# A change to a kernel

A Trainium2 kernel in raw Bass for eight cores. Each change is traced through the code before it is run; then its result is given, and at the end why.

## The inputs

From the reference program:

~~~python
kernel_name = 'mk_conv_preact_d2_conv_nchw256_r2_b7f186'
~~~

The reference program's inputs, by name, type and shape, before any split over the cores:

~~~text
x: float32 [16, 128, 56, 56]
L0_conv_ke_w: float32 [128, 16, 3, 3]
L0_conv_ke_g: float32 [128]
L0_conv_ke_b: float32 [128]
L0_conv_em1_w: float32 [64, 128, 1, 1]
L0_conv_em1_g: float32 [64]
L0_conv_em1_b: float32 [64]
L0_conv_em2_w: float32 [144, 32, 1, 1]
L0_conv_em2_bias: float32 [144]
L0_conv_gn_g: float32 [144]
L0_conv_gn_b: float32 [144]
L0_conv_c1_w: float32 [128, 64, 1, 1]
L0_conv_c1_g: float32 [128]
L0_conv_c1_b: float32 [128]
L0_conv_bn_g: float32 [128]
L0_conv_bn_b: float32 [128]
L0_conv_se1_w: float32 [64, 128, 1, 1]
L0_conv_se1_bias: float32 [64]
L0_conv_se_g: float32 [64]
L0_conv_se_b: float32 [64]
L0_conv_se2_w: float32 [256, 64, 1, 1]
L0_conv_se2_bias: float32 [256]
L1_conv_offset_w: float32 [18, 128, 3, 3]
L1_conv_offset_b: float32 [18]
L1_conv_deform_w: float32 [128, 128, 3, 3]
L1_conv_gn_gamma: float32 [128]
L1_conv_gn_beta: float32 [128]
~~~

## The kernel

This version passes the check below. Parts that the changes do not touch are left out, as marked.

~~~python
from contextlib import ExitStack
import numpy as np
import concourse.bass as bass
from concourse import mybir
from concourse.alu_op_type import AluOpType as ALU
ACT = mybir.ActivationFunctionType
F32 = mybir.dt.float32
F32R = mybir.dt.float32r
BF16 = mybir.dt.bfloat16
I32 = mybir.dt.int32
C = 128
CORES = 8
IMAGES = 2
HW = 56
PIX = HW * HW
PADW = HW + 2
TAPS = 9
ROWS = 8
CHUNKS = HW // ROWS
CPX = ROWS * HW
EPS = 1e-5
BN_SCALE = float(np.float32(1.0) / np.sqrt(np.float32(1.0 + EPS)))
HID = 64
SP = 8
KGROUPS = C // SP
REACH = 2
WIN = 11
TSTEP = WIN - 2 * (REACH + 1)
TILES = (HW - WIN) // TSTEP + 1
EDGE = WIN - REACH - 1
# ... lines 31 to 43 stand in the diff
COLS = 3
STAGED = COLS * QUARTER
KE_GROUPS = (((0,), (1, 2), (3,), (4, 5), (6,)), ((0, 1), (2,), (3, 4), (5,), (6,)))
KE_BUFFER = ((0, 1, 0, 1, 0), (1, 0, 1, 0, 1))
FIRST_ROWS = tuple(len(groups[0]) * ROWS + 1 for groups in KE_GROUPS)
SLOW_ROWS = 2
SLOW_SRC = SLOW_ROWS * HW
# ... lines 51 to 75 left out
    at = tuple(range(n)) if last else SAMPLES_AT
    return [at.index(t)] if t in at else []
SAMPLES_AT = (0, 1, 3, 4, 6, 7)
BANDS = IMAGES * TILES
def band_of(g):
    return ORDERS[g // TILES][g % TILES]
PARTS = [[range(0, TILES)]] * (BANDS - 1) + [[range(0, TILES // 2), range(TILES // 2, TILES)]]
# ... lines 83 to 88 stand in the diff
WINDOWS_AT = (0, 3, 6)
def new_chunks(order):
    need, seen = [], set()
    for s in range(TILES):
        rows = range(START[order[s]], START[order[s]] + SIZE[order[s]])
# ... lines 94 to 97 left out
NEW_CHUNKS = [new_chunks(order) for order in ORDERS]
def ring_uses():
# ... lines 100 to 105 left out
    for s in range(1, BANDS + 1):
# ... lines 107 to 114 left out
        uses[s][TAPS] += [("sample", s - 1, k) for k in pieces_at(band_of(s - 1), TAPS, s == BANDS)]
    share(BANDS, TAPS, BANDS - 1, 1, range(TAPS))
    return uses, work
def hats_at(g, t):
# ... lines 119 to 126 stand in the diff
PAIR_FIRST, PAIR_SECOND = (1, 3), (2, 4)
PAIR_ADDED = (3, 5)
# ... lines 129 to 135 stand in the diff
        out += [("ke", n, c, row) for row in range(COLS)] + [("k", n, c), ("c1", n, c), ("v", n, c)]
    if 1 <= c <= CHUNKS:
        out += [("em1", n, c - 1), ("h", n, c - 1)]
    if c >= 2:
        out += [("em2", n, c - 2)]
# ... lines 141 to 145 left out
def work_order():
    ke = lambda n, c: [("ke", n, c, row) for row in range(COLS)] + [("k", n, c)]
    c1 = lambda n, c: [("c1", n, c), ("v", n, c)]
    em1 = lambda n, c: [("em1", n, c), ("h", n, c)]
    em2 = lambda n, c: [("em2", n, c), ("w_stats", n, c)]
# ... lines 151 to 153 left out
    for c in range(CHUNKS + 2):
        turn = part_b_pieces(0, c)
        if c == 0:
# ... lines 157 to 183 stand in the diff
    for u in range(CHUNKS * TAPS):
        c, p = divmod(u, TAPS)
# ... lines 186 to 257 left out
ORDER_PLACE = {stage: i for i, stage in enumerate(ORDER_OF_WORK)}
SMALLS = ("x_mean", "w_mean", "rows", "hidden", "logits", "x1_mean", "d_mean", "far")
SMALL = {stage: i for i, stage in enumerate(stage for stage in ORDER_OF_WORK if stage[0] in SMALLS)}
ROOTS = ("x_scale", "w_scale", "x1_scale", "d_scale")
ROOT = {stage: i for i, stage in enumerate(stage for stage in ORDER_OF_WORK if stage[0] in ROOTS)}
# ... lines 263 to 268 stand in the diff
            if latest.get(b) is not None and latest[b] not in before:
                before.append(latest[b])
            latest[b] = use
            taken[b] = len(places)
        places[use] = banks, before
# ... lines 274 to 282 left out
    step = None
    for stage, *at in ORDER_OF_WORK:
# ... lines 285 to 294 left out
        elif stage == "tap":
            n, c, p = at
            u = c * TAPS + p
            if n == 0:
                take(("tap", n, u), (1, 2, 5)[u % 3])
            else:
                take(("tap", n, u), u % 4 if step is None else side(step))
        elif stage == "off" and at[2] == 0:
# ... lines 303 to 310 stand in the diff
            for i, p, taps in CONV_WORK[step][t]:
                if taps[0] == 0:
                    held.add(ring(("conv", i, p)))
                if taps[-1] == TAPS - 1:
                    b = places["conv", i, p][0][0]
# ... lines 316 to 320 left out
BANKS = bank_uses()
class Steps:
    def __init__(self, sem, per):
        self.sem, self.per = sem, per
    def value(self, image, k):
        return image * self.per + k
def build(nc, dram):
    x_d, out_d = dram["x"], dram["out"]
    ctx = ExitStack()
    with ctx:
        def sb(name, shape, dt=F32, scope=ctx):
            return scope.enter_context(nc.sbuf_tensor(name, shape, dt))
        def sem(name, per=0):
            s = ctx.enter_context(nc.semaphore(name))
            return Steps(s, per)
# ... lines 336 to 348 left out
        off_w = sb("off_w", [C, TAPS, REP])
        def_w = sb("def_w", [C, TAPS, C])
        se1_w = sb("se1_w_sb", [C, HID])
# ... lines 352 to 358 stand in the diff
        idle = sb("idle", [C, 4])
        x_0 = sb("x_0", [C, PIX])
        x_1 = sb("x_1", [C, PIX])
        k_im = sb("k_im", [C, PIX])
# ... lines 363 to 387 left out
        far = sb("far", [C, IMAGES * rounds + 2])
# ... lines 389 to 392 left out
        with ExitStack() as early:
            stage = [sb(f"stage_{i}", [STAGED, QUARTERS, n * PADW], scope=early) for i, n in enumerate(staged_rows)]
            vp_0 = sb("vp_0", [C, PADW, PADW], scope=early)
            h_0 = sb("h_0", [C, PIX], F32R, scope=early)
# ... lines 397 to 402 stand in the diff
        xp_of = xp_0, xp
        vp_of = vp_0, vp
        h_of = h_0, h_im
        k_of = d_im, k_im
# ... lines 407 to 410 left out
        R_of = R_0, y_im[:, :].bitcast(BF16)[0:OFFK, 0:PIX]
# ... lines 412 to 417 left out
        diag = y_im[:, 2 * CPX:2 * CPX + TAPS * C].rearrange("p (t c) -> p t c", t=TAPS)
        w_full = y_im[:, 2 * CPX + TAPS * C:2 * CPX + (TAPS + 3) * C].rearrange("p (t c) -> p t c", t=3)
        slow_parts = [SLOW_CHUNKS * C, TAPS * CPX, CPX, 2 * CPX]
        slow_at = [sum(slow_parts[:i]) for i in range(len(slow_parts))]
        slow_g, slow_samp, slow_x, slow_y = (fields[:, at:at + n] for at, n in zip(slow_at, slow_parts))
# ... lines 423 to 428 stand in the diff
        small = bank[7]
        pair_in = sem("pair_in")
# ... lines 431 to 433 left out
        coords_in = sem("coords_in")
# ... lines 435 to 486 left out
        off_mid = sem("off_mid", rounds)
        off_ready = sem("off_ready", rounds)
# ... lines 489 to 498 stand in the diff
        slot_mm = sem("slot_mm")
        slot_read = sem("slot_read")
# ... lines 501 to 504 left out
        slow_in = sem("slow_in")
# ... lines 506 to 529 left out
        PROD_SLOTS = CHUNKS - len(PAIR_ADDED)
# ... lines 531 to 541 left out
        def s_tap(q):
            return s_of(q // TAPS)[:, q % TAPS].rearrange("p r w -> p (r w)")
        def group(k):
            return range(WIN_TILES * k, min(WIN_TILES * (k + 1), TILES))
        def across(tiles):
            return slice(START[tiles[0]], START[tiles[-1]] + SIZE[tiles[-1]])
# ... lines 548 to 559 stand in the diff
        N_POOL = 1 + 4 * len(PADDED)
        N_VECS = 8
        AX = mybir.AxisListType.X
        def norm_small(j):
            return gs_tmp[:, j % 2, 0:3], gs_tmp[:, j % 2, 3:4]
        def of(n, i):
            first = n % IMAGES * 4 + i
# ... lines 567 to 577 left out
        def offsets_split(engine, ops, n, i, parts, rests):
            rows = len(OFF_ROUNDS[i]) * REP
            second, third, rest = parts[0:rows, 1, i, :], parts[0:rows, 2, i, :], rests[0:rows, i, :]
            engine.wait_ge(off_rest.sem, off_rest.value(n, i + 1))
            ops.tensor_copy(second, rest).then_inc(off_mid.sem, 1)
            engine.wait_ge(off_mid.sem, off_mid.value(n, i + 1))
            ops.tensor_tensor(third, rest, second, ALU.subtract).then_inc(off_ready.sem, 1)
        block = ctx.enter_context(nc.Block())
        @block.sync
        def _(sp):
            def load_x(n):
                for i, (lo, hi) in enumerate(((0, HALF * CPX), (HALF * CPX, PIX))):
                    sp.dma_start(x_of[n][:, lo:hi], x_d[n][:, lo:hi]).then_inc(x_in[n][i].sem, 16)
            def stage_image(n):
                for g, (cs, b) in enumerate(zip(KE_GROUPS[n], KE_BUFFER[n])):
                    if g < 2:
                        sp.wait_ge(xp_ready.sem, xp_ready.value(n, g + 1))
                    if g >= 2:
                        sp.wait_ge(ke_mm.sem, ke_mm.value(n, KE_GROUPS[n][g - 2][-1] + 1))
                    elif n > 0:
                        before = max(i for i, used in enumerate(KE_BUFFER[n - 1]) if used == b)
                        sp.wait_ge(ke_mm.sem, ke_mm.value(n - 1, KE_GROUPS[n - 1][before][-1] + 1))
                    size = (len(cs) * ROWS + 2) * PADW - 2
                    for i in range(QUARTERS):
                        rows = xp_of[n][i * QUARTER:(i + 1) * QUARTER].rearrange("p h w -> p (h w)")
                        for col in range(COLS):
                            at = cs[0] * ROWS * PADW + col
                            sp.dma_start(stage[b][col * QUARTER:(col + 1) * QUARTER, i, 0:size], rows[:, at:at + size]
                                         ).then_inc(staged[g].sem, 16)
            def load_coords(n):
                sp.wait_ge(r_cleared.sem, n + 1)
                sp.dma_start(R_of[n][3 * REP:OFFK, :], dram["coords"]).then_inc(coords_in.sem, 16)
            def move_offsets(n, parts, R):
                for i, cs in enumerate(OFF_ROUNDS):
                    sp.wait_ge(off_ready.sem, off_ready.value(n, i + 1))
                    for j, c in enumerate(cs):
                        for a in range(3):
                            sp.dma_start(R[a * REP:a * REP + OFFCH, c * CPX:(c + 1) * CPX], parts[j * REP:j * REP + OFFCH, a, i, :]
                                         ).then_inc(off_moved[c].sem, 16)
            def store_out(n, d, index, ends):
                at = 0
                for end in ends:
                    sp.wait_ge(y2_ready.sem, y2_ready.value(n, end))
                    sp.dma_start(out_d[index][:, at * CPX:end * CPX], d[:, at * CPX:end * CPX]).then_inc(out_stored.sem, 16)
                    at = end
            sp.dma_start(pair_avg[:], dram["pair_avg"]).then_inc(pair_in.sem, 16)
            load_x(0)
# ... lines 625 to 634 stand in the diff
            for n in range(IMAGES):
                store_out(n, d_of[n], n, OUT_PARTS[n])
            stored = 16 * sum(len(ends) for ends in OUT_PARTS)
# ... lines 638 to 644 stand in the diff
                sp.wait_ge(out_stored.sem, stored + 16 * IMAGES)
        @block.gpsimd
        def _(pool):
            pool.memset(half_neg[:], -0.5).then_inc(pool_set.sem, 1)
            for im in PADDED:
                for edge in (0, PADW - 1):
# ... lines 651 to 656 stand in the diff
                                   ).then_inc(gn_rstd.sem, 1)
            def take_wait(i):
                pool.tensor_tensor(idle[:, i % 4:i % 4 + 1], half_neg[:], half_neg[:], ALU.mult)
            def add(n, c, j):
# ... lines 661 to 667 left out
                pool.tensor_tensor(y, y, prod(n, (c * ADDS + j) % PROD_SLOTS), ALU.add).then_inc(added.sem, 1)
            def windows(g, k):
# ... lines 670 to 677 left out
                for j in range(len(group(k))):
                    last = pool.tensor_copy(
                        win[:, w % 2, j * SRC:(j + 1) * SRC].rearrange("p (r w) -> p r w", w=WIN),
                        xp1_of[d][:, y:y + WIN, x + TSTEP * j:x + TSTEP * j + WIN])
                last.then_inc(win_copied.sem, 1)
            def clear_offsets(n):
                pool.wait_ge(x1_moments_ready.sem, n + 1)
                pool.memset(R_of[n][0:3 * REP, :], 0.0).then_inc(r_cleared.sem, 1)
            def x1_first(n, i):
                pool.wait_ge(y_scaled.sem, y_scaled.value(n, i + 1))
                pool.tensor_tensor(chunk(x_of[n], i), chunk(x_of[n], i), chunk(y_of[n], i), ALU.add).then_inc(x1_part.sem, 1)
            def final_sum(n, i, d, x):
                pool.wait_ge(d_ready.sem, d_ready.value(n, i + 1))
                pool.tensor_tensor(chunk(d, i), chunk(d, i), chunk(x, i), ALU.add).then_inc(y2_ready.sem, 1)
# ... lines 692 to 714 left out
            with pool.If(pool.value_load(flag_i[0:1, 0:1], min_val=0, max_val=C) > 0):
                for m in range(IMAGES):
                    root(m, slow_root(m), GN_X1)
                    pool.wait_ge(xp1_ready.sem, xp1_ready.value(IMAGES + m + 1, 0))
                    for k in range(SLOW_GROUPS):
# ... lines 720 to 723 left out
                        pool.tensor_copy(rows3(win[:, k % 2, 0:WIN_TILES * SLOW_SRC]),
                                         xp1[:, y:y + SLOW_ROWS * WIN_TILES, 1:1 + HW]).then_inc(slow_copied.sem, 1)
# ... lines 726 to 731 left out
        def _(act):
            act.wait_ge(pool_set.sem, N_POOL)
            nc.scalar.activation(idle[:, 0:1], half_neg[:], ACT.Relu)
            def normalise_x(n):
                act.wait_ge(xp_scale.sem, n + 1)
                for rows in (slice(0, FIRST_ROWS[n]), slice(FIRST_ROWS[n], HW)):
                    nc.scalar.activation(inner(xp_of[n])[:, rows, :], rows3(x_of[n][:])[:, rows, :], ACT.Identity,
                                         scale=rstd[:, of(n, GN_X)], bias=shift[:, of(n, 0)]
                                         ).then_inc(xp_ready.sem, 1)
            def normalise_x1(n, x, to):
                act.wait_ge(xp1_scale.sem, n + 1)
                r = slice(0, NORM_ROWS)
                nc.scalar.activation(inner(to)[:, r, :], rows3(x[:])[:, r, :], ACT.Identity,
                                     scale=rstd[:, of(n, GN_X1)], bias=shift[:, of(n, 1)]
                                     ).then_inc(xp1_ready.sem, 1)
            def k_relu(n, c):
# ... lines 748 to 753 stand in the diff
            def v_scale(n, c):
                act.wait_ge(c1_mm.sem, c1_mm.value(n, c + 1))
                nc.scalar.activation(shifted(vp_of[n], 4, c), rows3(bank[BANKS["c1", n, c][0][0]][:, 0:CPX]), ACT.Identity,
                                     scale=bns[:, 1:2], bias=vec("c1_b")).then_inc(v_ready.sem, 1)
            def h_relu(n, c):
# ... lines 759 to 764 left out
                nc.scalar.activation(h_full[:, u % 2, :], z[HID:C], ACT.Relu, scale=bns[HID:C, 2:3],
                                     bias=vec("em1_b")[HID:C]).then_inc(h_read.sem, 1)
            def y_relu(n, c):
                act.wait_ge(added.sem, added.value(n, (c + 1) * ADDS))
                nc.scalar.activation(chunk(y_of[n], c), chunk(y_of[n], c), ACT.Relu, scale=bns[:, 3:4],
                                     bias=vec("bn_b"), accum_out=sums[:, 1, n, c:c + 1]).then_inc(y_ready.sem, 1)
            def y_scale(n, i):
                if i == 0:
                    act.wait_ge(att_chain.sem, att_chain.value(n + 1, 0))
                nc.scalar.activation(chunk(y_of[n], i), chunk(y_of[n], i), ACT.Copy, scale=att[:, 0:1]).then_inc(y_scaled.sem, 1)
            def offsets_first(n, i, place, parts):
                rows = len(OFF_ROUNDS[i]) * REP
                act.wait_ge(off_mm.sem, off_mm.value(n, i + 1))
                nc.scalar.activation(parts[0:rows, 0, i, :], place[0:rows, 0:CPX], ACT.Identity,
                                     bias=vec("offset_b", rows)).then_inc(off_hi.sem, 1)
            def read_sample(i, k):
# ... lines 781 to 784 left out
                src = bank[BANKS["sample", i, k][0][0]][:, 0:nt * n]
                to = field_of(i)[:, t0:t0 + nt, :, across(tiles)]
                if len(tiles) == 1:
                    to = to.rearrange("p t r w -> p (t r) w")
                    src = src.rearrange("p (q w) -> p q w", w=SIZE[tiles[0]])
# ... lines 790 to 796 stand in the diff
                act.wait_ge(slot_mm.sem, SLOT["conv", i, p] + 1)
# ... lines 798 to 825 stand in the diff
                act.wait_ge(logit_ready.sem, n + 1)
                nc.scalar.activation(att[:, 4:6], att[:, 2:4], ACT.Exp).then_inc(exp_ready.sem, 1)
            def finish(n, i, d):
                act.wait_ge(d_scale.sem, n + 1)
                nc.scalar.activation(chunk(d, i), chunk(d, i), ACT.Relu, scale=shift[:, of(n, 2)], bias=shift[:, of(n, 3)]
# ... lines 831 to 855 left out
            with act.If(act.value_load(flag_i[0:1, 0:1], min_val=0, max_val=C) > 0):
                act.wait_ge(late_in.sem, N_LATE)
                for m in range(IMAGES):
# ... lines 859 to 861 left out
                    for c in range(CHUNKS):
                        for t in range(TAPS):
# ... lines 864 to 868 left out
                            nc.scalar.activation(slow_x[0:SLOW_SRC], slow_x[0:SLOW_SRC], ACT.Relu, scale=-1.0,
                                                 bias=1.0).then_inc(slow_hx.sem, 1)
                            for u in range(SLOW_CHUNKS):
                                if u >= 2:
                                    act.wait_ge(slow_s.sem, r * SLOW_CHUNKS + u - 1)
                                nc.scalar.activation(slow_y[0:SLOW_SRC, u % 2, :], bank[1][0:SLOW_SRC, 0:CPX], ACT.Abs,
                                                     bias=slow_bias[:, u:u + 1]).then_inc(slow_ay.sem, 1)
# ... lines 876 to 884 left out
        def _(dve):
# ... lines 886 to 1035 left out
            def x1_sum(n, i):
# ... lines 1037 to 1042 left out
                if i >= 2:
                    c = i - 2
                    dve.wait_ge(x1_ready.sem, x1_ready.value(n, c + 1))
                    last = nc.vector.bn_stats(st[:, c, :], chunk(x, c))
# ... lines 1047 to 1056 left out
            def normalise_x1(n, x, to):
                dve.wait_ge(xp1_scale.sem, n + 1)
                r = slice(NORM_ROWS, HW)
                nc.vector.tensor_scalar(inner(to)[:, r, :], rows3(x[:])[:, r, :], rstd[:, of(n, GN_X1)], shift[:, of(n, 1)],
                                        ALU.mult, ALU.add).then_inc(xp1_ready.sem, 1)
            def offsets_rest(n, i, place, parts, rests):
                rows = len(OFF_ROUNDS[i]) * REP
                dve.wait_ge(off_hi.sem, off_hi.value(n, i + 1))
                nc.vector.scalar_tensor_tensor(rests[0:rows, i, :], place[0:rows, 0:CPX], vec("offset_b", rows), parts[0:rows, 0, i, :],
                                               ALU.add, ALU.subtract).then_inc(off_rest.sem, 1)
            def offsets_reach(n, i, parts):
                rows = len(OFF_ROUNDS[i]) * REP
# ... lines 1069 to 1071 left out
            def far_most():
# ... lines 1073 to 1075 left out
                nc.vector.tensor_scalar(far[:, n + 1:n + 2], far[:, n:n + 1], float(REACH), None, ALU.is_ge
                                        ).then_inc(far_ready.sem, 1)
            def far_flag():
                i = SMALL["far",]
                dve.wait_ge(small_mm.sem, i + 1)
# ... lines 1081 to 1097 stand in the diff
                place = bank[BANKS["sources", w][0][0]]
                dve.wait_ge(win_mm.sem, w + 1)
                if g:
                    dve.wait_ge(slot_mm.sem, SLOT["sample", g - 1, last_piece(band_of(g - 1), tiles[-1])] + 1)
                nc.vector.tensor_copy(gT[:, tiles[0]:tiles[-1] + 1, :], place[0:SRC, 0:len(tiles) * C].rearrange(
                    "p (j c) -> p j c", c=C)).then_inc(win_read.sem, 1)
            def band_stats(g):
                d, s = divmod(g, TILES)
                b = band_of(g)
                dve.wait_ge(slot_read.sem, SLOT["conv", g, len(PARTS[g]) - 1] + 1)
# ... lines 1108 to 1117 stand in the diff
                    band_stats(g - 3)
                if g == BANDS and t == TAPS:
                    band_stats(g - 2)
                    band_stats(g - 1)
            def d_moments(n):
                dve.wait_ge(d_stats.sem, (n + 1) * TILES)
                moments(chain(d_chain, n), std[:], MV_D, d_moments_ready)
            def d_norm(n, i, j):
# ... lines 1126 to 1131 left out
                nc.vector.tensor_tensor(shift[:, of(n, 3)], vec("gn_beta"), tmp, ALU.subtract).then_inc(d_scale.sem, 1)
            def final_sum(n, i):
                d = d_of[n]
                dve.wait_ge(d_ready.sem, d_ready.value(n, i + 1))
                nc.vector.tensor_tensor(chunk(d, i), chunk(d, i), chunk(x_of[n], i), ALU.add).then_inc(y2_ready.sem, 1)
# ... lines 1137 to 1162 left out
            with dve.If(dve.value_load(flag_i[0:1, 0:1], min_val=0, max_val=C) > 0):
                for m in range(IMAGES):
# ... lines 1165 to 1177 left out
                    for c in range(CHUNKS):
                        for t in range(TAPS):
                            r = (m * CHUNKS + c) * TAPS + t
                            dve.wait_ge(slow_hx.sem, r + 1)
                            for u in range(SLOW_CHUNKS):
                                dve.wait_ge(slow_ay.sem, r * SLOW_CHUNKS + u + 1)
                                ay = slow_y[0:SLOW_SRC, u % 2, :]
                                nc.vector.tensor_scalar(ay, ay, 1.0, -1.0, ALU.min, ALU.add).then_inc(slow_uy.sem, 1)
# ... lines 1186 to 1192 left out
                        nc.vector.bn_stats(std[:, c, :], bank[5][:, 0:CPX]).then_inc(slow_stats.sem, 1)
# ... lines 1194 to 1197 left out
        def _(pe):
            mm = nc.tensor.matmul
            def bank_free(*use):
                for kind, *at in BANKS[use][1]:
                    if kind in SMALLS:
                        pe.wait_ge(small_read.sem, SMALL[(kind, *at)] + 1)
                    elif kind == "ke":
                        pe.wait_ge(k_ready.sem, k_ready.value(at[0], at[1] + 1))
                    elif kind == "c1":
                        pe.wait_ge(v_ready.sem, v_ready.value(at[0], at[1] + 1))
                    elif kind == "em1":
                        pe.wait_ge(h_read.sem, h_read.value(at[0], at[1] + 1))
                    elif kind == "em2":
                        pe.wait_ge(em2_read.sem, em2_read.value(at[0], at[1] + 1))
                    elif kind == "tap":
                        pe.wait_ge(prod_ready.sem, prod_ready.value(at[0], at[1] + 1))
                    elif kind == "off":
# ... lines 1215 to 1220 stand in the diff
                        pe.wait_ge(slot_read.sem, SLOT[(kind, *at)] + 1)
            def keep_clock(times, chunks=0):
# ... lines 1223 to 1226 left out
            def group_mean(kind, ready, image):
                pe.wait_ge(ready.sem, image + 1)
                mm(small[:, 0:3], pair_avg[:], mv[:, kind, :], start=True, stop=True).then_inc(small_mm.sem, 1)
            def kernel_mean(n):
                pe.wait_ge(w_moments_ready.sem, n + 1)
                mm(small[:, 0:3], gsel[:], mvw[:], start=True, stop=False)
                mm(small[:, 0:3], gsel[last_tap], mvw2, start=False, stop=True).then_inc(small_mm.sem, 1)
            def kernel_rows(n, part):
                pe.wait_ge(diag_ready.sem, diag_ready.value(n, part + 1))
                mm(small[:, 0:3 * C], ones[:], diag[:, 3 * part:3 * part + 3, :].rearrange("p t c -> p (t c)"), start=True, stop=True
                   ).then_inc(small_mm.sem, 1)
            def ke(n, c, row):
                if row == 0:
                    bank_free("ke", n, c)
                g = next(i for i, cs in enumerate(KE_GROUPS[n]) if c in cs)
                if row == 0:
                    pe.wait_ge(staged[g].sem, staged[g].value(n + 1, 0))
                top = (c - KE_GROUPS[n][g][0]) * ROWS + row
                place = bank[BANKS["ke", n, c][0][0]]
                for i in range(QUARTERS):
                    seen = stage[KE_BUFFER[n][g]][:, i, :].rearrange("p (h w) -> p h w", w=PADW)[:, top:top + ROWS, 0:HW]
                    last = mm(place[i * QUARTER:(i + 1) * QUARTER, 0:CPX], ke_w[:, i, row, :], seen,
                              start=row == 0, stop=row == COLS - 1)
                if row == COLS - 1:
                    last.then_inc(ke_mm.sem, 1)
            def c1(n, c):
                bank_free("c1", n, c)
                pe.wait_ge(xp_ready.sem, xp_ready.value(n + 1, 0))
                mm(bank[BANKS["c1", n, c][0][0]][:, 0:CPX], c1_w[:], shifted(xp_of[n], 4, c), start=True, stop=True
                   ).then_inc(c1_mm.sem, 1)
            def em1(n, c):
                bank_free("em1", n, c)
                pe.wait_ge(k_ready.sem, k_ready.value(n, c + 1))
                o = bank[BANKS["em1", n, c][0][0]][:, 0:CPX]
                mm(o, em1_w[:, 0, :], shifted(xp_of[n], 4, c), start=True, stop=False)
                mm(o, em1_w[:, 1, :], chunk(k_of[n], c), start=False, stop=True).then_inc(em1_mm.sem, 1)
            def em2(n, c):
# ... lines 1264 to 1270 left out
            def tap(n, c, p):
# ... lines 1272 to 1278 left out
                mm(place, inv_lo[:, TAP_ORDER[p], :], chunk(h_of[n], c), start=False, stop=True).then_inc(we_mm.sem, 1)
            def attention_hidden(n):
                pe.wait_ge(gap_ready.sem, n + 1)
                mm(small[0:HID, 0:1], se1_w[:], gap[:, 2:3], start=True, stop=True).then_inc(small_mm.sem, 1)
            def attention_logits(n):
                pe.wait_ge(t_ready.sem, n + 1)
                mm(small[:, 0:1], se2_w[:, 0, :], se_t[:, 1:2], start=True, stop=True)
                mm(small[:, 1:2], se2_w[:, 1, :], se_t[:, 1:2], start=True, stop=True).then_inc(small_mm.sem, 1)
            def offsets(n, i, t, x, place):
                if i == 0 and t == 0:
                    pe.wait_ge(xp1_ready.sem, xp1_ready.value(n + 1, 0))
                for j, c in enumerate(OFF_ROUNDS[i]):
                    last = mm(place[j * REP:(j + 1) * REP, 0:CPX], off_w[:, t, :], shifted(x, t, c),
                              start=t == 0, stop=t == TAPS - 1)
                if t == TAPS - 1:
                    last.then_inc(off_mm.sem, 1)
# ... lines 1295 to 1298 left out
            def samples(i, k):
# ... lines 1300 to 1304 left out
                for u, j in enumerate(tiles):
                    last = mm(bank[BANKS["sample", i, k][0][0]][:, u * n:(u + 1) * n], gT[:, j, :],
                              s_of(i)[:, t0:t0 + nt, :, across((j,))], start=True, stop=True)
                last.then_inc(slot_mm.sem, 1)
            def convolution(i, p, taps):
                cols, n = part_of(i, p)
                if taps[0] == 0:
                    bank_free("conv", i, p)
                    done = SLOT["sample", i, last_piece(band_of(i), PARTS[i][p][-1])]
                    pe.wait_ge(slot_read.sem, done + 1)
                for t in taps:
                    last = mm(bank[BANKS["conv", i, p][0][0]][:, 0:n], def_w[:, t, :], field_of(i)[:, t, :, cols],
                              start=t == 0, stop=t == TAPS - 1)
                if taps[-1] == TAPS - 1:
                    last.then_inc(slot_mm.sem, 1)
            def transposes(g, k):
                w = WIN_GROUPS * g + k
                bank_free("sources", w)
                pe.wait_ge(win_copied.sem, w + 1)
                place = bank[BANKS["sources", w][0][0]]
                for j in range(len(group(k))):
# ... lines 1326 to 1348 stand in the diff
                for share in CONV_WORK[g][t]:
                    convolution(*share)
                if g < BANDS and t in WIN_AT:
                    transposes(g, WIN_AT.index(t))
# ... lines 1353 to 1358 left out
            for stage_name, *at in ORDER_OF_WORK:
# ... lines 1360 to 1369 left out
                elif stage_name == "off":
                    n, i, t = at
                    if t == 0:
                        bank_free("off", n, i)
                    offsets(n, i, t, xp1_of[n], bank[BANKS["off", n, i][0][0]])
                elif stage_name in stages:
# ... lines 1376 to 1382 stand in the diff
                for m in range(IMAGES):
                    pe.wait_ge(small_read.sem, slow_small(m))
# ... lines 1385 to 1388 left out
                    for k in range(SLOW_GROUPS):
# ... lines 1390 to 1392 left out
                        for u in range(WIN_TILES):
                            last = nc.tensor.transpose(bank[6][0:SLOW_SRC, C * u:C * (u + 1)],
                                                       win[:, k % 2, SLOW_SRC * u:SLOW_SRC * (u + 1)], ident[:])
                        last.then_inc(slow_win.sem, 1)
                    for c in range(CHUNKS):
                        for t in range(TAPS):
                            r = (m * CHUNKS + c) * TAPS + t
                            pe.wait_ge(slow_win_read.sem, (m + 1) * SLOW_GROUPS)
# ... lines 1401 to 1407 stand in the diff
                                pe.wait_ge(slow_s.sem, r * SLOW_CHUNKS + u + 1)
                                mm(bank[4][:, 0:CPX], slow_g[:, u, :], slow_S[:, u % 2, :], start=u == 0,
                                   stop=u == SLOW_CHUNKS - 1).then_inc(slow_mm.sem, 1)
                            pe.wait_ge(slow_ev.sem, r + 1)
                        for t in range(TAPS):
                            last = mm(bank[5][:, 0:CPX], def_w[:, t, :], slow_samp[:, t, 0:CPX], start=t == 0, stop=t == TAPS - 1)
                        last.then_inc(slow_conv.sem, 1)
# ... lines 1415 to 1418 left out
def layouts(a):
# ... lines 1420 to 1425 left out
    for o in range(C):
        g = o // per
        first = g * per % QUARTER
# ... lines 1429 to 1431 left out
    em1 = np.zeros((C, 2, HID), f)
    em2 = np.zeros((HID, TAPS, KGROUPS), f)
# ... lines 1434 to 1453 left out
    given = {"offset_b": ob, "em2_bias_a": kb[:C], "em2_bias_b": kb[C:], "se2_bias0": a["se2_bias"][0::2],
             "se2_bias1": a["se2_bias"][1::2], "em1_g": np.tile(a["em1_g"], 2), "em1_b": np.tile(a["em1_b"], 2)}
# ... lines 1456 to 1463 left out
def constants():
    f = np.float32
    bf = mybir.dt.np(BF16)
# ... lines 1467 to 1477 left out
    def selection(rows, sy, sx):
        s = np.zeros((OFFK, AXES, TAPS, len(sy)), f)
        for a, src in enumerate((sy, sx)):
            for t in range(TAPS):
                for p in range(3):
                    s[p * REP + a * TAPS + t, a, t] = 1.0
# ... lines 1484 to 1491 stand in the diff
    return d
def kernel(**inputs):
# ... lines 1494 to 1502 left out
    dram = {n: nc.dram_tensor(f"in_{n}", v.shape, mybir.dt.from_np(v.dtype), kind="ExternalInput").ap()
            for n, v in shapes.items()}
    dram["out"] = nc.dram_tensor("out", (IMAGES, C, PIX), F32, kind="ExternalOutput").ap()
# ... lines 1506 to 1509 left out
~~~

## The check

Each version is built for the chip and then run in the instruction-level simulator with its race detector on. The run must end, and the outputs must be finite and agree with the reference within bounds. A version can fail by a data race, a semaphore race, a deadlock, NaN or inf, wrong values, a read of memory that it has not written, or a refusal by the build. The simulator fills memory that was never written with NaN and refuses most reads of bytes that still belong to an earlier tile.

## Change 1, to the kernel above

~~~diff
--- before.py
+++ after.py
@@ -31,13 +31,18 @@
 SRC = WIN * WIN
 START = [0] + [EDGE + TSTEP * i for i in range(TILES - 2)] + [HW - EDGE]
 SIZE = [EDGE] + [TSTEP] * (TILES - 2) + [EDGE]
-ORDERS = (list(range(TILES)), [1, 2, 0, *range(3, TILES - 2), TILES - 1, TILES - 2])
+ORDERS = ([*range(TILES - 4), TILES - 1, *range(TILES - 4, TILES - 1)], [1, 2, 0, *range(3, TILES - 2), TILES - 1, TILES - 2])
 FIELDS = 3
 AXES = 2
 OFFCH = AXES * TAPS
 REP = 32
 CROWS = 5
 OFFK = 3 * REP + CROWS
+HAT_TAPS = 5
+HAT_GROUPS = -(-TAPS // HAT_TAPS)
+HAT_ONE = HAT_TAPS * WIN
+HAT_LOW = 64
+HAT_ROWS = HAT_LOW + HAT_ONE
 OFF_ROUNDS = ((0, 1, 2, 3), (4, 5, 6))
 QUARTER = 32
 QUARTERS = C // QUARTER
@@ -83,6 +88,7 @@
 LAST_AT = (6, 7, 8)
 LAST_TAPS = TAPS // len(LAST_AT)
 STATS_AT = 1
+HATS_AT = (2, 5)
 WIN_AT = (4, 7, TAPS)
 def window_read_at(g):
     return WIN_AT if g < CHUNKS - EARLY else (5, 8, TAPS)
@@ -119,8 +125,11 @@
     if g == BANDS or t == TAPS:
         return []
     q = g * TAPS + t
-    first = [q] if q % (TILES * TAPS) == 0 else []
-    return first + ([q + 1] if (q + 1) % (TILES * TAPS) else [])
+    first = [("dist", g, a) for a in range(AXES)] + [("hats", q)] if q % (TILES * TAPS) == 0 else []
+    ahead = [("hats", q + 1)] if (q + 1) % (TILES * TAPS) else []
+    if t in HATS_AT and (g + 1) % TILES:
+        ahead += [("dist", g + 1, HATS_AT.index(t))]
+    return first + ahead
 RING, CONV_WORK = ring_uses()
 SLOT = {use: i for i, use in enumerate(use for step in RING for at in step for use in at)}
 TAP_ORDER = (0, 5, 6, 7, 8, 1, 2, 3, 4)
@@ -129,7 +138,6 @@
 ADDS = TAPS - 1 - len(PAIR_FIRST)
 EARLY = 3
 FINISH = CHUNKS
-ACT_CUTS = CHUNKS - EARLY
 def part_b_pieces(n, c):
     out = []
     if c < CHUNKS:
@@ -157,27 +165,20 @@
             turn += [*em1(0, 0), ("keep_clock", 8)]
         elif c == 1:
             turn = [stage for stage in turn if stage[0] not in ("em1", "h")] + [("x_norm", 1)]
-        if c == CHUNKS:
-            k = ke(1, 0)
-            turn = [*em1(0, c - 1), k[0], ("em2", 0, c - 2), ("h_low", 0, c - 1), ("w_stats", 0, c - 2), k[1]]
-        elif c > CHUNKS:
-            turn += k[2:]
         out += turn
-    k = ke(1, 1)
-    out += [("w_moments", 0), ("w_mean", 0), k[0], ("w_var", 0), ("w_scale", 0), ("diag", 0, 0), k[1], ("diag", 0, 1)]
-    out += [("rows", 0, 0), ("weights", 0, 0), k[2], k[3], ("diag", 0, 2), ("rows", 0, 1), ("weights", 0, 1), *c1(1, 0)]
-    out += [("rows", 0, 2), ("weights", 0, 2), *c1(1, 1), *em1(1, 0), ("h_low", 1, 0)]
+    out += [("w_moments", 0), ("w_mean", 0), ("w_var", 0), ("w_scale", 0), ("diag", 0, 0), ("rows", 0, 0), ("diag", 0, 1)]
+    out += [("weights", 0, 0), ("rows", 0, 1), ("diag", 0, 2), ("weights", 0, 1), ("rows", 0, 2), ("weights", 0, 2)]
     rest = []
-    for s in range(2, CHUNKS + 2):
-        conv = s < CHUNKS
+    for s in range(CHUNKS + 2):
+        conv, mixed = s < CHUNKS, 1 <= s <= CHUNKS
         rest += ke(1, s)[:1] if conv else []
         rest += [("w_stats", 1, s - 3)] if s >= 3 else []
         rest += ke(1, s)[1:2] if conv else []
-        rest += em1(1, s - 1) if s <= CHUNKS else []
+        rest += em1(1, s - 1) if mixed else []
         rest += ke(1, s)[2:] if conv else []
-        rest += [("h_low", 1, s - 1)] if s <= CHUNKS else []
+        rest += [("h_low", 1, s - 1)] if mixed else []
         rest += c1(1, s) if conv else []
-        rest += [("em2", 1, s - 2)]
+        rest += [("em2", 1, s - 2)] if s >= 2 else []
     cost = {"ke": 4, "em1": 4, "c1": 2, "em2": 2}
     total = sum(cost.get(stage[0], 0) for stage in rest)
     spent = 0
@@ -263,6 +264,7 @@
 def bank_uses():
     places, latest, taken, held = {}, {}, {}, set()
     beside_deform = [0]
+    beside_hats = [0]
     def take(use, *banks):
         before = []
         for b in banks:
@@ -303,8 +305,9 @@
             take(("off", *at[:2]), 4 + at[1] if at[0] == 0 else 7)
         elif stage == "step":
             step, t = at
-            for q in hats_at(step, t):
-                take(("hats", q), 2 * (q % 2), 2 * (q % 2) + 1)
+            for use in hats_at(step, t):
+                take(use, 2 * (beside_hats[0] % 2), 2 * (beside_hats[0] % 2) + 1)
+                beside_hats[0] += 1
             for use in RING[step][t]:
                 if use[0] == "sample":
                     ring(use)
@@ -352,7 +355,8 @@
         se2_w = sb("se2_w_sb", [HID, 2, C])
         vecs = sb("vecs", [C, len(VECS)])
         gn3 = sb("gn3", [C, 3, TAPS])
-        sel = sb("sel", [OFFK, OFFCH, SRC], BF16)
+        far_w = sb("far_w", [OFFK, AXES, HAT_GROUPS, HAT_ROWS], BF16)
+        hat_w = sb("hat_w", [HAT_ROWS, AXES, HAT_TAPS, SRC], F32R)
         slow_bias = sb("slow_bias", [SLOW_SRC, SLOW_CHUNKS])
         bns = sb("bns", [C, 6])
         half_neg = sb("half_neg", [C, 1])
@@ -397,6 +401,7 @@
             xp_0 = sb("xp_0", [C, PADW, PADW], scope=early)
         fields = sb("fields", [C, s_edge + (FIELDS - 1) * s_mid])
         R_0 = sb("R_0", [OFFK, PIX], BF16)
+        far_of = [sb(f"far_{i}", [HAT_ROWS, AXES, HAT_GROUPS, rows * HW], F32R) for i, rows in enumerate((EDGE, TSTEP))]
         gT = sb("gT", [SRC, TILES, C])
         win = sb("win", [C, 2, WIN_TILES * SRC])
         x_of = x_0, x_1
@@ -423,6 +428,7 @@
         slow_g = slow_g[0:SLOW_SRC].rearrange("p (u c) -> p u c", c=C)
         slow_samp = slow_samp.rearrange("p (t q) -> p t q", t=TAPS)
         slow_y = slow_y.rearrange("p (a q) -> p a q", a=2)
+        slow_sel = k_im[0:OFFK, 0:OFFCH * SLOW_SRC // 2].bitcast(BF16).rearrange("p (t s) -> p t s", t=OFFCH)
         slow_S = gT[0:SLOW_SRC].rearrange("p j c -> p (j c)")[:, 0:2 * CPX].rearrange("p (a q) -> p a q", a=2)
         pair = [ctx.enter_context(nc.psum_tensor(f"pair{i}", [C, 2, 512], F32)) for i in range(4)]
         bank = [pair[i // 2][:, i % 2, :] for i in range(8)]
@@ -489,10 +495,13 @@
         off_moved = [sem(f"off_moved_{c}", 16 * 3) for c in range(CHUNKS)]
         far_part = sem("far_part")
         bc_mm = sem("bc_mm")
-        ax_ready = sem("ax_ready")
+        far_mm = sem("far_mm")
+        far_first = sem("far_first")
+        far_low = sem("far_low")
+        hat_w_in = sem("hat_w_in")
+        hat_w_set = sem("hat_w_set")
         hx_ready = sem("hx_ready")
         p_ready = sem("p_ready")
-        s_ready = sem("s_ready")
         win_copied = sem("win_copied")
         win_mm = sem("win_mm")
         win_read = sem("win_read")
@@ -548,12 +557,15 @@
         def part_of(i, p):
             tiles = PARTS[i][p]
             return across(tiles), SIZE[band_of(i)] * sum(SIZE[j] for j in tiles)
+        def far_hats(g):
+            assert g % 2 == 0 or SIZE[band_of(g)] == TSTEP
+            return far_of[g % 2][:, :, :, 0:columns(g)]
         def columns(g):
             return SIZE[band_of(g)] * HW
         LOADS = [(vecs[:], "vecs"), (ke_w[:], "ke_w"), (c1_w[:], "c1_w"), (em1_w[:], "em1_w"), (em2_w[:], "em2_w"),
                  (gn3[:], "gn3"), (gsel[:], "gsel"), (ident[:], "ident"), (ones[:], "ones"),
                  (se1_w[:], "se1_w"), (se2_w[:], "se2_w"), (off_w[:], "off_w"), (def_w[:], "def_w"),
-                 (sel[:], "sel"), (slow_bias[:], "slow_bias")]
+                 (far_w[:], "far_w"), (slow_bias[:], "slow_bias")]
         EARLY_LOADS = 11
         N_CONST, N_LATE = 16 * EARLY_LOADS, 16 * (len(LOADS) - EARLY_LOADS)
         PADDED = (xp_0, vp_0, xp, vp, xp1)
@@ -625,10 +637,11 @@
             for tile, name in LOADS[:EARLY_LOADS]:
                 sp.dma_start(tile, dram[name]).then_inc(consts_in.sem, 16)
             load_x(1)
+            sp.dma_start(k_im[0:HAT_ROWS, 0:AXES * HAT_TAPS * SRC], dram["hat_w"]).then_inc(hat_w_in.sem, 16)
             stage_image(0)
+            stage_image(1)
             for tile, name in LOADS[EARLY_LOADS:]:
                 sp.dma_start(tile, dram[name]).then_inc(late_in.sem, 16)
-            stage_image(1)
             for n in range(IMAGES):
                 load_coords(n)
                 move_offsets(n, parts_of[n], R_of[n])
@@ -638,7 +651,7 @@
             sp.wait_ge(out_stored.sem, stored)
             sp.wait_ge(flag_set.sem, 1)
             with sp.If(sp.value_load(flag_i[0:1, 0:1], min_val=0, max_val=C) > 0):
-                sp.dma_start(sel[:, :, 0:SLOW_SRC], dram["slow_sel"]).then_inc(slow_in.sem, 16)
+                sp.dma_start(slow_sel, dram["slow_sel"]).then_inc(slow_in.sem, 16)
                 for m in range(IMAGES):
                     move_offsets(IMAGES + m, parts_of[0], R_of[0])
                     store_out(IMAGES + m, d_im, m, (FINISH,))
@@ -651,6 +664,9 @@
                     pool.memset(im[:, edge, :], 0.0).then_inc(pool_set.sem, 1)
                     pool.memset(im[:, 1:HW + 1, edge:edge + 1], 0.0).then_inc(pool_set.sem, 1)
             pool.wait_ge(pool_set.sem, N_POOL)
+            pool.wait_ge(hat_w_in.sem, 16)
+            pool.tensor_copy(hat_w[:].rearrange("p a t s -> p (a t s)"), k_im[0:HAT_ROWS, 0:AXES * HAT_TAPS * SRC]
+                             ).then_inc(hat_w_set.sem, 1)
             def root(n, i, kind):
                 pool.wait_ge(gn_var.sem, i + 1)
                 pool.tensor_tensor(rstd[:, of(n, kind)], var[:, of(n, kind)], half_neg[:], ALU.pow
@@ -748,6 +764,8 @@
                 if n == 0 and c == 0:
                     act.wait_ge(consts_in.sem, N_CONST)
                     act.wait_ge(vecs_set.sem, N_VECS)
+                if n == 1 and c == 0:
+                    act.wait_ge(hat_w_set.sem, 1)
                 act.wait_ge(ke_mm.sem, ke_mm.value(n, c + 1))
                 nc.scalar.activation(chunk(k_of[n], c), bank[BANKS["ke", n, c][0][0]][:, 0:CPX], ACT.Relu, scale=bns[:, 0:1],
                                      bias=vec("ke_b"), accum_out=sums[:, 0, n, c:c + 1]).then_inc(k_ready.sem, 1)
@@ -790,7 +808,7 @@
                 else:
                     to = to.rearrange("p t r (j w) -> p j (t r) w", j=len(tiles))
                     src = src.rearrange("p (j q w) -> p j q w", j=len(tiles), w=SIZE[tiles[0]])
-                nc.scalar.activation(to, src, ACT.Copy, scale=1.0 if i < ACT_CUTS else -1.0).then_inc(slot_read.sem, 1)
+                nc.scalar.activation(to, src, ACT.Copy, scale=-1.0).then_inc(slot_read.sem, 1)
             def read_conv(i, p):
                 b = band_of(i)
                 cols, n = part_of(i, p)
@@ -798,28 +816,25 @@
                 nc.scalar.activation(rows3(d_of[i // TILES])[:, START[b]:START[b] + SIZE[b], cols],
                                      bank[BANKS["conv", i, p][0][0]][:, 0:n].rearrange("p (r w) -> p r w", r=SIZE[b]),
                                      ACT.Copy).then_inc(slot_read.sem, 1)
-            def distances(q):
+            def distances(g, a):
+                act.wait_ge(far_mm.sem, g * AXES + a + 1)
+                both = pair[BANKS["dist", g, a][0][0] // 2][0:HAT_ROWS, :, 0:columns(g)]
+                nc.scalar.activation(far_hats(g)[:, a], both, ACT.Abs)
+                nc.scalar.activation(both[HAT_LOW:HAT_ROWS], both[HAT_LOW:HAT_ROWS], ACT.Abs).then_inc(far_first.sem, 1)
+            def hat_x(q):
                 act.wait_ge(bc_mm.sem, q + 1)
-                both = pair[q % 2][0:SRC, :, 0:columns(q // TAPS)]
-                nc.scalar.activation(both, both, ACT.Abs).then_inc(ax_ready.sem, 1)
-            def hat_x(q):
-                act.wait_ge(ax_ready.sem, q + 1)
-                nc.scalar.activation(s_tap(q), bank[2 * (q % 2)][0:SRC, 0:columns(q // TAPS)], ACT.Relu, scale=-1.0, bias=1.0
+                nc.scalar.activation(s_tap(q), bank[BANKS["hats", q][0][0]][0:SRC, 0:columns(q // TAPS)], ACT.Relu, scale=-1.0
                                      ).then_inc(hx_ready.sem, 1)
-            def cut(q):
-                act.wait_ge(p_ready.sem, q + 1)
-                nc.scalar.activation(s_tap(q), s_tap(q), ACT.Relu, scale=-1.0).then_inc(s_ready.sem, 1)
             def step(g, t):
-                q = g * TAPS + t
-                made = hats_at(g, t)
-                if made and made[0] == q:
-                    distances(made.pop(0))
+                far = [use[1:] for use in hats_at(g, t) if use[0] == "dist"]
+                if g < BANDS and t < TAPS and (g * TAPS + t) % (TILES * TAPS) == 0:
+                    for use in far:
+                        distances(*use)
+                    far = []
                 if g < BANDS and t < TAPS:
-                    hat_x(q)
-                for ahead in made:
-                    distances(ahead)
-                if g < ACT_CUTS and t:
-                    cut(q - 1)
+                    hat_x(g * TAPS + t)
+                for use in far:
+                    distances(*use)
                 for kind, i, k in RING[g][t]:
                     (read_sample if kind == "sample" else read_conv)(i, k)
             def exponentials(n):
@@ -1081,17 +1096,17 @@
                 nc.vector.tensor_copy(flag_f[:], small[0:1, 0:1]).then_inc(small_read.sem, 1)
                 dve.wait_ge(small_read.sem, i + 1)
                 nc.vector.tensor_copy(flag_i[:], flag_f[:]).then_inc(flag_set.sem, 1)
+            def distances_low(g, a):
+                dve.wait_ge(far_first.sem, g * AXES + a + 1)
+                first = BANKS["dist", g, a][0][0]
+                low = far_hats(g)[HAT_LOW:HAT_ROWS, a]
+                nc.vector.tensor_tensor(low, pair[first // 2][HAT_LOW:HAT_ROWS, :, 0:columns(g)], low, ALU.subtract
+                                        ).then_inc(far_low.sem, 1)
             def product(q):
                 to = s_tap(q)
                 dve.wait_ge(hx_ready.sem, q + 1)
-                nc.vector.scalar_tensor_tensor(to, bank[2 * (q % 2) + 1][0:SRC, 0:columns(q // TAPS)], -1.0, to,
-                                               ALU.add, ALU.mult).then_inc(p_ready.sem, 1)
-            def cut(q):
-                to = s_tap(q)
-                if q == ACT_CUTS * TAPS:
-                    dve.wait_ge(s_ready.sem, q)
-                dve.wait_ge(p_ready.sem, q + 1)
-                nc.vector.tensor_scalar(to, to, 0.0, None, ALU.min).then_inc(s_ready.sem, 1)
+                nc.vector.scalar_tensor_tensor(to, bank[BANKS["hats", q][0][1]][0:SRC, 0:columns(q // TAPS)], 0.0, to,
+                                               ALU.min, ALU.mult).then_inc(p_ready.sem, 1)
             def sources(g, k):
                 w = WIN_GROUPS * g + k
                 tiles = group(k)
@@ -1108,10 +1123,15 @@
                 nc.vector.bn_stats(std[:, s, :], d_of[d][:, START[b] * HW:(START[b] + SIZE[b]) * HW]).then_inc(d_stats.sem, 1)
             def step(g, t):
                 q = g * TAPS + t
+                far = [use[1:] for use in hats_at(g, t) if use[0] == "dist"]
+                if g < BANDS and t < TAPS and q % (TILES * TAPS) == 0:
+                    for use in far:
+                        distances_low(*use)
+                    far = []
                 if g < BANDS and t < TAPS:
                     product(q)
-                if ACT_CUTS <= g < BANDS and t:
-                    cut(q - 1)
+                for use in far:
+                    distances_low(*use)
                 if g < BANDS and t in window_read_at(g):
                     sources(g, window_read_at(g).index(t))
                 if t == STATS_AT and g >= 3:
@@ -1215,6 +1235,8 @@
                         pe.wait_ge(off_rest.sem, off_rest.value(at[0], at[1] + 1))
                     elif kind == "hats":
                         pe.wait_ge(p_ready.sem, at[0] + 1)
+                    elif kind == "dist":
+                        pe.wait_ge(far_low.sem, at[0] * AXES + at[1] + 1)
                     elif kind == "sources":
                         pe.wait_ge(win_read.sem, at[0] + 1)
                     else:
@@ -1326,23 +1348,34 @@
                     last = nc.tensor.transpose(place[0:SRC, C * j:C * (j + 1)], win[:, w % 2, SRC * j:SRC * (j + 1)],
                                                ident[:])
                 last.then_inc(win_mm.sem, 1)
+            def distances(g, a):
+                d, s = divmod(g, TILES)
+                at, n = START[band_of(g)] * HW, columns(g)
+                bank_free("dist", g, a)
+                if g == 0 and a == 0:
+                    pe.wait_ge(hat_w_set.sem, 1)
+                if s == 0:
+                    pe.wait_ge(coords_in.sem, 16 * (d + 1))
+                for c in NEW_CHUNKS[d][s]:
+                    pe.wait_ge(off_moved[c].sem, off_moved[c].value(d + 1, 0))
+                first = BANKS["dist", g, a][0][0]
+                for k in range(HAT_GROUPS):
+                    last = mm(pair[first // 2][0:HAT_ROWS, k, 0:n], far_w[:, a, k, :], R_of[d][:, at:at + n], start=True, stop=True)
+                last.then_inc(far_mm.sem, 1)
+            def hats(q):
+                g, t = divmod(q, TAPS)
+                bank_free("hats", q)
+                if t == 0:
+                    pe.wait_ge(far_low.sem, (g + 1) * AXES)
+                for a in reversed(range(AXES)):
+                    got = mm(bank[BANKS["hats", q][0][1 - a]][0:SRC, 0:columns(g)], hat_w[:, a, t % HAT_TAPS, :],
+                             far_hats(g)[:, a, t // HAT_TAPS], start=True, stop=True)
+                got.then_inc(bc_mm.sem, 1)
             def step(g, t):
-                for q in hats_at(g, t):
-                    d, s = divmod(q // TAPS, TILES)
-                    tap_q, at = q % TAPS, START[band_of(q // TAPS)] * HW
-                    bank_free("hats", q)
-                    if tap_q == 0 and s == 0:
-                        pe.wait_ge(coords_in.sem, 16 * (d + 1))
-                    if tap_q == 0:
-                        for c in NEW_CHUNKS[d][s]:
-                            pe.wait_ge(off_moved[c].sem, off_moved[c].value(d + 1, 0))
-                    n = columns(q // TAPS)
-                    for a in range(AXES):
-                        got = mm(bank[2 * (q % 2) + 1 - a][0:SRC, 0:n], sel[:, a * TAPS + tap_q, :], R_of[d][:, at:at + n],
-                                 start=True, stop=True)
-                    got.then_inc(bc_mm.sem, 1)
+                for use in hats_at(g, t):
+                    (distances if use[0] == "dist" else hats)(*use[1:])
                 if g and t == 0:
-                    pe.wait_ge(s_ready.sem, g * TAPS)
+                    pe.wait_ge(p_ready.sem, g * TAPS)
                 for kind, i, k in RING[g][t]:
                     if kind == "sample":
                         samples(i, k)
@@ -1376,7 +1409,7 @@
                     stages[stage_name](*at)
             pe.wait_ge(flag_set.sem, 1)
             with pe.If(pe.value_load(flag_i[0:1, 0:1], min_val=0, max_val=C) > 0):
-                pe.wait_ge(s_ready.sem, BANDS * TAPS)
+                pe.wait_ge(p_ready.sem, BANDS * TAPS)
                 pe.wait_ge(slot_read.sem, len(SLOT))
                 pe.wait_ge(win_read.sem, BANDS * WIN_GROUPS)
                 pe.wait_ge(slow_in.sem, 16)
@@ -1401,7 +1434,7 @@
                             for moved in off_moved:
                                 pe.wait_ge(moved.sem, moved.value(IMAGES + m + 1, 0))
                             for a in range(AXES):
-                                last = mm(bank[1 - a][0:SLOW_SRC, 0:CPX], sel[:, a * TAPS + t, 0:SLOW_SRC],
+                                last = mm(bank[1 - a][0:SLOW_SRC, 0:CPX], slow_sel[:, a * TAPS + t, :],
                                           chunk(R_0, c, OFFK), start=True, stop=True)
                             last.then_inc(slow_bc.sem, 1)
                             for u in range(SLOW_CHUNKS):
@@ -1484,8 +1517,22 @@
                 s[3 * REP, a, t] = (t // 3 if a == 0 else t % 3) - 1 - src
                 s[3 * REP + rows + a, a, t] = 1.0
         return s.reshape(OFFK, OFFCH, len(sy)).astype(bf)
+    far_w = np.zeros((OFFK, AXES, HAT_GROUPS, HAT_ROWS), f)
+    hat_w = np.zeros((HAT_ROWS, AXES, HAT_TAPS, SRC), f)
     p = np.arange(SRC)
-    d["sel"] = selection(1, p // WIN, p % WIN)
+    for a, at in enumerate((p // WIN, p % WIN)):
+        for t in range(TAPS):
+            group, k = divmod(t, HAT_TAPS)
+            for first in (0, HAT_LOW):
+                rows = slice(first + k * WIN, first + (k + 1) * WIN)
+                far_w[[part * REP + a * TAPS + t for part in range(3)], a, group, rows] = 1.0
+                far_w[3 * REP, a, group, rows] = (t // 3 if a == 0 else t % 3) - 1 - np.arange(WIN)
+                far_w[3 * REP + 1 + a, a, group, rows] = 1.0
+                hat_w[first + k * WIN + at, a, k, p] = 1.0
+    far_w[3 * REP, :, :, HAT_ONE] = 1.0
+    hat_w[HAT_ONE] = -1.0
+    d["far_w"] = far_w.astype(bf)
+    d["hat_w"] = hat_w.reshape(HAT_ROWS, -1)
     p = np.arange(SLOW_SRC)
     d["slow_sel"] = selection(3, p // HW, p % HW)
     d["slow_bias"] = np.tile(-SLOW_ROWS * np.arange(SLOW_CHUNKS, dtype=f), (SLOW_SRC, 1))
~~~

### Trace

**1. Inventory, in diff order.**
- `ORDERS[0]` becomes 0..5, 9, 6, 7, 8. New HAT constants: 5 taps, 2 groups, HAT_ONE = 55, HAT_LOW = 64, HAT_ROWS = 119.
- `HATS_AT = (2, 5)`; `hats_at` now yields `dist` and `hats` uses. ACT_CUTS goes.
- Work order: image 1's ke and c1 for chunks 0 and 1, and em1 for chunk 0, move into `rest`.
- `bank_uses`: hats and dist alternate over pairs 0 and 1 by a counter.
- SBUF: `sel` goes; `far_w`, `hat_w`, `far_of` come; `slow_sel` becomes a view of `k_im`.
- Semaphores: `ax_ready` and `s_ready` go; `far_mm`, `far_first`, `far_low`, `hat_w_in`, `hat_w_set` come.
- SP: hat_w is staged in `k_im`; `stage_image(1)` moves before the late loads. Pool: copy to `hat_w`. ACT: wait in `k_relu`, scale always -1, `distances`, `hat_x`. DVE: `distances_low`, `product`. PE: `distances`, `hats`, p_ready waits. Constants are rebuilt.

**2. Arithmetic of the hats.** WIN = 11, TSTEP = 5, EDGE = 8, TILES = 10. `far_w` sums the three bf16 parts, adds the tap shift minus position 0..10, and adds coordinate row 3·REP+1+a, the row `selection(1, ...)` used. Rows 0..54 and 64..118 get equal distances; row 55 gets 1 from the ones row. In group 1 only k = 0..3 exist, so rows 44..54 are written zeros.

ACT stores |d| rounded to F32R on all 119 rows, then makes PSUM rows 64..118 absolute. DVE writes `low = |d| - rounded`. `hat_w` sums both copies and row 55 at -1, giving |d|-1. `hat_x` is relu(1-|dx|); `product` is min(|dy|-1, 0)·hx, the negated weight. `read_sample` uses `scale=-1.0` for every band, so the sign returns.

Is an axis swapped? The PE puts a = 1 in bank `[0][0]`, read by `hat_x`, and a = 0 in `[0][1]`, read by `product`. Both meet.

**3. Band order and sizes.** `far_of[0]` holds 448 columns, `far_of[1]` 280. Edge bands sit at g = 0 and 6 in image 0, and at g = 12 and 18 in image 1 (order 1,2,0,...,7,9,8). All are even, so the assertion holds. They are also multiples of three, matching one edge-sized and two mid-sized fields if the rotation is by g; that line is not printed. NEW_CHUNKS is recomputed from the order.

**4. PE, ACT and DVE loops.** Step (0,0): dist(0,0) on pair 0, dist(0,1) on pair 1, hats(0) on pair 0, hats(1) on pair 1. ACT performs both distances before `hat_x(0)`; DVE performs both lows before `product(0)`. PE needs far_low 1 for the bank, far_low ≥ 2 for hats(0), and far_low 2 for pair 1. No engine needs a later PE instruction first.

Middle, t = 2: hats(3) takes one pair. dist(g+1,0) takes the other and waits for product(2), which DVE does in its step 2 before `distances_low`. At t = 3, hats(4) needs product(3), whose input hats(3) is already issued. At t = 4, hats(5) needs the dist's far_low, issued by DVE in step 2. At t = 5 the same holds for axis 1.

Image edge: at g = 9 no dist is made ahead; at q = 90 `hats_at` supplies both axes and hats 90, and ACT and DVE take the early branch. Last: hats_at stops at q = 179; p_ready ends at 180 = BANDS·TAPS. far_low counts run 2g+a+1 in issue order, so no wait is met by the wrong increment.

**5. Reuse of far.** dist(g) overwrites the buffer that hats of g-2 read. ACT waits far_mm 2g+a+1, posted by a matmul issued after those hats; the Trainium skill's TensorE page says matmuls complete in program order. PE had earlier waited for the g-2 lows, which orders DVE's old writes too.

**6. The two Abs instructions.** The first has no increment; the second writes PSUM rows the first reads and posts `far_first`. Is DVE's rewrite of far rows 64..118 ordered after the first? ACT is strict FIFO by the PSUM page, and the second follows the first in the same stream. The second consumes PSUM, not the first's output, so there is no read-after-write within ACT. The write-after-read on PSUM follows stream order. Whether the race detector accepts it no printed line shows; this remains a residual risk. DVE reads the banks only after far_first, and PE returns only after far_low, so no bank is shared in time.

**7. Operand legality.** Partitions 64..118 start at 64, 55 rows. `distances_low` takes one PSUM input and one SBUF input, same start. Outputs of 448 columns fit a 512-word bank, and the two groups lie in two banks with one matmul each. F32R operands are written by Pool copy, ACT and DVE into F32R tiles. Stationary width 121 in F32R: the Trainium skill names no even-width rule.

**8. k_im staging.** 1210 words fit 3136. SP has no wait before this DMA, so Pool's `hat_w_in` wait clears. `k_relu(1,0)` waits `hat_w_set`, and PE's first dist waits it too. Slow_sel needs 1008 words, is loaded after `out_stored`, and PE waits `slow_in`. Other early users of `k_im` are not printed.

**9. SP order.** Do the late loads starve? `stage_image(1)` waits up to ke_mm of image 1 chunk 4, produced in `rest`. The late four are off_w, def_w, far_w and slow_bias, needed only from the offsets on. se1_w and se2_w are within the first 11. No cycle appears. The reordered work keeps ke → k → em1 → h → h_low → c1 per chunk; w_stats still starts at s = 3. The default turn at c = CHUNKS relies on lines not printed.

**10. Space and aliasing.** Late region: fields 36288 + R_0 6272 + far 11648 + gT 5120 + win about 3872 = 63200 bytes. Early region: xp_0 and vp_0 at 13456 each, h_0 12544, stages of about 10 and 18 rows giving 25984, total 65440. The new tiles stay under the early peak. Persistent growth is 952 + 4840 - 4356 = 1436 bytes; the whole total cannot be formed. far's first write follows far_mm, behind off_moved and the earlier image work in PE order, so early tiles appear finished.

**11. Weighing.** No certain fault emerged. The riskiest new access is DVE's in-place rewrite of far rows 64..118 against the unsignalled first Abs; it is closed by `.then_inc(far_first.sem, 1)` on the following ACT instruction in a FIFO queue. Next come the detector's view of that pair and the unseen SBUF total. The forecast is a pass.

Verdict before the run: it passes the check (chance of passing: 73 in 100).

### Result

The version failed with a data race.

~~~text
RaceCondition: Single-core race (core 0)
WRITE(pair0) without proper synchronization with prior op READ(pair0) which is Activation instruction #82, but this WRITE is only synchronized with Activation instructions through #78.
Prior Instruction I-1248 : ACT Activation wait:S[far_mm]>=1 out=[dt.float32r@far_0_set:[[1792, 119], [1, 896]]] in=[dt.float32@pair0_set:[[1024, 119], [512, 2], [1, 448]], 0, 1, 0] func=ActivationFunctionType.Abs 
Current Instruction I-1249 : ACT Activation out=[dt.float32@pair0_set+65536:[[1024, 55], [512, 2], [1, 448]]] in=[dt.float32@pair0_set+65536:[[1024, 55], [512, 2], [1, 448]], 0, 1, 0] func=ActivationFunctionType.Abs  update:S[far_first]++1
~~~

## Trying a fix

The message sets I-1249, the second Abs of `distances`, which writes `pair0` at +65536 over 55 partitions (rows 64 to 118), against I-1248, the first Abs, Activation instruction #82, which reads all 119 rows. The writer is synchronised only through #78, so nothing but queue order lies between. Step 6 named this pair and let stream order settle it. The change set it off by leaving `nc.scalar.activation(far_hats(g)[:, a], both, ACT.Abs)` without an increment, while the next line rewrites its source in place. DVE then reads and rewrites that instruction's `far` rows on the second one's increment alone. A repair can post the first Abs's completion and make ACT wait on it before the second. Using `far_first` for both halves needs no new semaphore, but DVE must then wait for both counts.

~~~diff
--- before.py
+++ after.py
@@ -820,5 +820,6 @@
                 act.wait_ge(far_mm.sem, g * AXES + a + 1)
                 both = pair[BANKS["dist", g, a][0][0] // 2][0:HAT_ROWS, :, 0:columns(g)]
-                nc.scalar.activation(far_hats(g)[:, a], both, ACT.Abs)
+                nc.scalar.activation(far_hats(g)[:, a], both, ACT.Abs).then_inc(far_first.sem, 1)
+                act.wait_ge(far_first.sem, 2 * (g * AXES + a) + 1)
                 nc.scalar.activation(both[HAT_LOW:HAT_ROWS], both[HAT_LOW:HAT_ROWS], ACT.Abs).then_inc(far_first.sem, 1)
             def hat_x(q):
@@ -1098,5 +1099,5 @@
                 nc.vector.tensor_copy(flag_i[:], flag_f[:]).then_inc(flag_set.sem, 1)
             def distances_low(g, a):
-                dve.wait_ge(far_first.sem, g * AXES + a + 1)
+                dve.wait_ge(far_first.sem, 2 * (g * AXES + a) + 2)
                 first = BANKS["dist", g, a][0][0]
                 low = far_hats(g)[HAT_LOW:HAT_ROWS, a]
~~~

Pair number 2g+a now gives two increments, in ACT order. ACT waits for the odd count before rewriting PSUM, and DVE waits for the following even count, which covers both instructions. The total is 80 over 20 bands, and no wait needs a later instruction, so no deadlock arises. Space is unchanged. What remains is a fault that the first one hid: an early tile under `far_of`, or an unprinted user of `k_im`. That keeps the chance below certainty. Chance of passing: 80 in 100.

The patched version passed the check.

The run confirms that a count on the first Abs and the ACT wait before the second remove the report, and that nothing hidden behind it fails the check; the patched version was not run on a chip. The patch cures the fault: it orders the PSUM rewrite behind the read. The printed lines show no other place to mend.

## Why change 1 failed

The deciding rule is the one that the message applies: issue order on one engine does not order a later compute instruction's write behind an earlier one's read, so a wait that covers that read's completion, or an explicit drain, is needed. Before the change, `distances` had a single Abs, in place, with `ax_ready` as its increment, and `hat_x` waited for that count before it read the result.

On a chip the reported pair alone likely does no harm. The write stores |d|, and Abs of |d| is again |d|, so an early overwrite gives the same value. That follows from the code; not run.

The trace in hindsight. Step 6 went wrong. It found the exact pair, then let it go: "The write-after-read on PSUM follows stream order." The Trainium skill's PSUM page gives ScalarE a strict FIFO queue, but that is issue order, and the trace never established that the first Abs had finished reading. Step 11 then ranked a different pair first, DVE's rewrite of the far rows against the first Abs, and named `.then_inc(far_first.sem, 1)` as what closes it. That increment belongs to the second Abs and fires after its write, so whatever it does for DVE, it cannot order that write behind the first read.

The code before the change showed the kernel's habit: `hat_x` opened with `act.wait_ge(ax_ready.sem, q + 1)`, a wait on a count from its own engine. In `far_flag` DVE likewise waits for its own `small_read` before the next copy. The new pair had neither, and the patched version supplies both. Step 6 did leave the detector's view as a residual risk, but the forecast was still a pass. Step 9 also misstates the order in `rest`: turn s holds `c1` of chunk s but `em1`, `h` and `h_low` of chunk s-1, so within a chunk `c1` comes before `em1`, not after `h_low`. That slip has no part in the failure. The counts in steps 3, 4 and 8 agree with the printed code; those of step 10 rest in part on left-out lines, such as the ones that set `s_edge`, `WIN_TILES` and `staged_rows`.

To carry over. When two compute instructions run on one engine and the later one overwrites what the earlier one reads, look for a wait or an explicit drain before the later one that orders it after the earlier one's completion, a wait by the earlier one's own count or by a count that follows from it; FIFO issue order alone does not satisfy this race detector.
